# A change to a kernel

A Trainium2 kernel in raw Bass. Each change is traced through the code before it is run; then its result is given, and at the end why.

## The inputs

From the reference program:

~~~python
kernel_name = 'mk_decoder_preln_d1_seqx_r8_5bb291'
~~~

The reference program's inputs, by name, type and shape:

~~~text
x: float32 [8, 256, 128]
ctx_1024: float32 [8, 256, 128]
L0_attn_norm_w: float32 [128]
L0_attn_Wq: float32 [128, 1024]
L0_attn_Wkv: float32 [128, 2048]
L0_attn_Wout: float32 [1024, 128]
L0_attn_Wg: float32 [128, 16]
L0_ffn_Wg: float32 [128, 12]
L0_ffn_Wup: float32 [12, 128, 512]
L0_ffn_bup: float32 [12, 512]
L0_ffn_Wdown: float32 [12, 512, 128]
L0_ffn_bdown: float32 [12, 128]
~~~

## The kernel

This version passes the check below. Parts that the changes do not touch are left out, as marked.

~~~python
from contextlib import ExitStack
import numpy as np
import concourse.bass as bass
from concourse import mybir
F32 = mybir.dt.float32
F32R = mybir.dt.float32r
BF16 = mybir.dt.bfloat16
I32 = mybir.dt.int32
ALU = mybir.AluOpType
ACT = mybir.ActivationFunctionType
AX = mybir.AxisListType
P = 128
B, S, D = 8, 256, 128
T = S // P
NT = B * T
H, DH = 16, 64
# ... lines 17 to 36 left out
SCALE = DH ** -0.5
NEG = -3.0e38
FOUND = 3.0e38
LN_EPS = 1e-5
# ... lines 41 to 46 left out
    base = (np.arange(0, RD, 2, dtype=np.float32) + np.float32(0.4 * RD)) / np.float32(1.4 * RD)
    pos = np.arange(S, dtype=np.float32)
    scale = base[None, :] ** (pos / np.float32(512.0))[:, None]
    inv = np.float32(1.0) / np.float32(10000.0) ** (np.arange(half, dtype=np.float32) / np.float32(half))
    angle = pos[:, None] * inv[None, :]
    gamma = np.float32(1.0) - np.exp(np.linspace(np.log(1 / 32), np.log(1 / 512), RH)).astype(np.float32)
    decay = gamma.astype(np.float64)[None, :] ** np.arange(S)[:, None]
    sign = np.tile([-1.0, 1.0], half)
    out = []
    for s, g in ((scale, decay), (1.0 / scale, 1.0 / decay)):
        for f, w in ((np.cos(angle), np.ones(RD)), (np.sin(angle), sign)):
            t = np.repeat(f.astype(np.float64) * s, 2, axis=1) * w
            out.append((g[:, :, None] * t[:, None, :]).reshape(S, RH * RD))
    return np.stack(out).reshape(4, T, P, D).transpose(2, 0, 1, 3).astype(np.float32).copy()
def bc(ap, dim, n):
    shape = list(ap.shape)
    return ap.unsqueeze(dim).broadcast_to(shape[:dim] + [n] + shape[dim:])
def decoder(nc, x, ctx, norm_w, wq, wkv, wout, wg, f_wg, f_wup, f_bup, f_wdown, f_bdown, tables, out):
    with ExitStack() as stack:
        def sb(name, shape, dt=F32):
            return stack.enter_context(nc.sbuf_tensor(name, shape, dt))
        def bank(name):
            return stack.enter_context(nc.psum_tensor(name, [P, 512], F32))
        def sem(name):
            return stack.enter_context(nc.semaphore(name))
        x_all = sb("x_all", [P, NT, D])
        wq_sb = sb("wq_sb", [P, H * DH])
        wkv_sb = sb("wkv_sb", [P, 2 * H * DH])
        wout_sb = sb("wout_sb", [P, PAIRS, D])
        wg_sb = sb("wg_sb", [P, H])
        fwg_sb = sb("fwg_sb", [P, E])
        normw_sb = sb("normw_sb", [P, 1])
        tab = sb("tab", [P, 4, T, D])
        bup_sb = sb("bup_sb", [P, E, HC])
        bup_rows = sb("bup_rows", [E * HC, P])
        wqk_hi = sb("wqk_hi", [P, 2, H * DH], F32R)
        wqk_lo = sb("wqk_lo", [P, 2, H * DH], F32R)
        wv_hi = sb("wv_hi", [P, H * DH], F32R)
        wv_lo = sb("wv_lo", [P, H * DH], F32R)
        xT_hi = sb("xT_hi", [P, S], F32R)
        xT_lo = sb("xT_lo", [P, S], F32R)
        xN = sb("xN", [P, S])
        xN_hi = sb("xN_hi", [P, S], F32R)
        xN_lo = sb("xN_lo", [P, S], F32R)
        qk = sb("qk", [P, 2, S])
        ident = sb("ident", [P, P])
        ident16 = sb("ident16", [P, P], BF16)
        mask16 = sb("mask16", [P, 2, P], BF16)
        tri = sb("tri", [P, P])
        ones = sb("ones", [P, P])
        tri_r = sb("tri_r", [P, P], F32R)
        ones_r = sb("ones_r", [P, P], F32R)
# ... lines 99 to 108 stand in the diff
        gate = sb("gate", [P, T, H])
        v_sb = sb("v_sb", [P, T, H, DH])
        nmx = sb("nmx", [P, 2, 2, 2])
# ... lines 112 to 118 stand in the diff
        x2b = sb("x2b", [P, T, D])
        bst = sb("bst", [P, T, 6])
        bmv = sb("bmv", [P, T, 2])
        brs = sb("brs", [P, T])
        brs3 = sb("brs3", [P, T])
        xn2 = sb("xn2", [P, T, D])
        xc3 = sb("xc3", [P, T, D])
        xn3 = sb("xn3", [P, T, D])
        xn3T = sb("xn3T", [P, S])
        ctx_b = sb("ctx_b", [P, T, D])
        kq1 = sb("kq1", [P, T, D])
        kq2 = sb("kq2", [P, T, D])
        kt = sb("kt", [P, T, D])
        qt = sb("qt", [P, T, D])
        kv = sb("kv", [P, T, 2, HALF])
        sum4 = sb("sum4", [P, HALF // RD, 4])
        sum2 = sb("sum2", [P, HALF // RD, 2])
        prod = sb("prod", [P, 2, HALF])
        ret = sb("ret", [P, T, D])
        lg = sb("lg", [P, T, LGW])
        top = sb("top", [P, T, MAX8])
        pick = sb("pick", [P, T, MAX8])
        rep = sb("rep", [P, T, LGW])
        hit = sb("hit", [P, T, E])
        dl = sb("dl", [P, T, E])
        el = sb("el", [P, T, E])
        es = sb("es", [P, T])
        er = sb("er", [P, T])
        hit16 = sb("hit16", [P, T, E], BF16)
        tri16 = sb("tri16", [P, P], BF16)
        ones16 = sb("ones16", [P, P], BF16)
        hw = sb("hw", [P, T, E])
        cwb = sb("cwb", [P, T, E])
        region = sb("region", [P, E])
        filled = sb("filled", [P, E])
        place = sb("place", [P, T, E])
        slot1 = sb("slot1", [P, T, E])
        last3 = sb("last3", [P, T, MAX8])
        same = sb("same", [P, T, TOPK, E])
        samew = sb("samew", [P, T, TOPK, E])
        slot_i = sb("slot_i", [P, T, TOPK], I32)
        result_row = sb("result_row", [P, T, TOPK], I32)
        packed = sb("packed", [P, T, TOPK, ROW])
        padding = sb("padding", [P, PAD // P, ROW])
        count = sb("count", [P, E])
        steps256 = sb("steps256", [P, N // SLOTS])
        more = sb("more", [P, E, N // SLOTS])
        tiles_of = sb("tiles_of", [P, E])
        upto = sb("upto", [P, E, E])
        uptot = sb("uptot", [P, E, E])
        ends = sb("ends", [P, E])
        tau = sb("tau", [P, ROUNDS * DEPTH])
        real = sb("real", [P, ROUNDS * DEPTH])
        held = sb("held", [P, DEPTH])
        landed = sb("landed", [P, DEPTH], I32)
        past = sb("past", [P, LATE, E])
        moved = sb("moved", [P, LATE, E])
        eid = sb("eid", [P, LATE])
        rows = sb("rows", [P, LATE])
        whole = sb("whole", [P, E])
        begun = sb("begun", [P, E])
        ahead = sb("ahead", [P, E])
        used = sb("used", [P, E])
        base = sb("base", [P, E + 1])
        jump = sb("jump", [P, E])
        tau256 = sb("tau256", [P, LATE])
        first_plan = sb("first_plan", [P, 2, EARLY], I32)
        plan = sb("plan", [P, 2, LATE], I32)
        pad_row = sb("pad_row", [P, E], I32)
        wup_sb = sb("wup_sb", [P, DEPTH, HID])
        wdn_sb = sb("wdn_sb", [P, DEPTH, HC, D])
        row_i = sb("row_i", [P, DEPTH, HALVES], I32)
        weight = sb("weight", [P, DEPTH, HALVES])
        bdn_sb = sb("bdn_sb", [P, E, D])
        xg = sb("xg", [P, DEPTH, HALVES, ROW])
        wup_hi = sb("wup_hi", [P, 2, HID], F32R)
        wup_lo = sb("wup_lo", [P, 2, HID], F32R)
        xgT_hi = sb("xgT_hi", [P, 2, SLOTS], F32R)
        xgT_lo = sb("xgT_lo", [P, 2, SLOTS], F32R)
        with nc.sbuf_tensor("kv_hi", [P, T, 2, HALF], F32R) as kv_hi, nc.sbuf_tensor("kv_lo", [P, T, 2, HALF], F32R) as kv_lo:
            pass
        hT = sb("hT", [P, 2, HC, SLOTS])
        y_in = sb("y_in", [P, TOPK * FOUT * D])
        y_sb = sb("y_sb", [P, DEPTH, HALVES, D])
        y3 = [a[:, 0:TOPK * FOUT * D].rearrange("p (k n d) -> p k n d", k=TOPK, n=FOUT) for a in (
            wkv_sb, y_in,
            p_sb[:, :, :, :].rearrange("p a h k -> p (a h k)"), pT[:, :, :, :].rearrange("p a h k -> p (a h k)"))]
        kv_last = wkv_sb[:, :].rearrange("p (t a n) -> p t a n", t=T, a=2)
        spare = sb("spare", [P, 1])
        spare_p = sb("spare_p", [P, 3 + T * TOPK])
        sc = stack.enter_context(nc.psum_tensor("sc", [P, 3, 512], F32))
        zb = bank("zb")
# ... lines 211 to 216 stand in the diff
            return ob if b == B - 1 and half else xb
        def ffn_out(n):
            return ob if n > 1 and n % 2 == 0 else zb
        FIRST, OTHERS = slice(0, P), slice(P, H * DH)
        LAST_CHAIN = 3
        def score_bank(w, h):
            return 1 if h else 2 * w
        def score_place(w, h):
            return score_bank(w, h) - w
        ld_x, ld_xs, ld_wq, ld_wk, ld_wv, ld_wo, ld_n, ld_g, ld_tab, ld_bd, ld_ctx, stored = (
            sem(n) for n in ("ld_x", "ld_xs", "ld_wq", "ld_wk", "ld_wv", "ld_wo", "ld_n", "ld_g", "ld_tab", "ld_bd", "ld_ctx", "stored"))
        ld_e = [sem(f"ld_e{u}") for u in range(DEPTH)]
        ld_d = [sem(f"ld_d{u}") for u in range(DEPTH)]
        scattered = [sem(f"scattered{u}") for u in range(DEPTH)]
        dispatched, padded, ld_y = sem("dispatched"), sem("padded"), [sem(f"ld_y{c}") for c in range(NT // FOUT)]
        consts = sem("consts")
        consts_v = sem("consts_v")
        tables_ready = sem("tables_ready")
        pe_bup, a_bup, a_wqk = sem("pe_bup"), sem("a_bup"), sem("a_wqk")
        stat1 = sem("stat1")
        pe_S, pe_T, pe_PV, pe_Z, pe_XT, pe_G, pe_V, pe_OUT, pe_RET, pe_XN, pe_LG = (
            sem(n) for n in ("pe_S", "pe_T", "pe_PV", "pe_Z", "pe_XT", "pe_G", "pe_V", "pe_OUT",
                             "pe_RET", "pe_XN", "pe_LG"))
        v_nm, v_split, v_xlo, v_rg, v_norm, v_V, v_x1, v_x2, v_xn2, v_ret, v_xc3, v_xn3, v_lg, v_dl, v_xrn, v_chain = (
            sem(n) for n in ("v_nm", "v_split", "v_xlo", "v_rg", "v_norm", "v_V", "v_x1", "v_x2", "v_xn2", "v_ret", "v_xc3", "v_xn3",
                             "v_lg", "v_dl", "v_xrn", "v_chain"))
        a_P, a_PA, a_qk, a_hi_wv, a_PT, a_V, a_xT, a_xN, a_ge, a_xn3T, a_el = (
            sem(n) for n in ("a_P", "a_PA", "a_qk", "a_hi_wv", "a_PT", "a_V", "a_xT", "a_xN", "a_ge", "a_xn3T", "a_el"))
        a_kv, v_kv = sem("a_kv"), sem("v_kv")
        p_kv, p_q, p_sum, p_ret, p_pack, p_keep, p_cell, p_chain = (
            sem(n) for n in ("p_kv", "p_q", "p_sum", "p_ret", "p_pack", "p_keep", "p_cell", "p_chain"))
        pe_CNT, v_hit, v_filled, v_slot, v_pad, v_first, v_plan, v_fin = (sem(n) for n in ("pe_CNT", "v_hit", "v_filled", "v_slot", "v_pad", "v_first", "v_plan", "v_fin"))
        f_row = sem("f_row")
        f_T, f_hi, f_w, f_xg, f_up, f_gelu, f_dn, f_y, f_out = (
            sem(n) for n in ("f_T", "f_hi", "f_w", "f_xg", "f_up", "f_gelu", "f_dn", "f_y", "f_out"))
        xs = nc.dram_tensor("tokens_by_expert", (ROWS, ROW), F32, kind="Internal").ap()
        ys = nc.dram_tensor("results_by_token", (TOPK * N, D), F32, kind="Internal").ap()
        def at(b, per, k):
            if isinstance(b, tuple):
                return b[0] * per + (b[1] * per + k)
            return b * per + k
        def wait(eng, s, value):
            if not isinstance(value, int) or value > 0:
                eng.wait_ge(s, value)
        def back(b):
            return (b[0], b[1] - 1) if isinstance(b, tuple) else b - 1
        def after(b):
            return (b[0], b[1] + 1) if isinstance(b, tuple) else b + 1
        def tile_of(b, t):
            return (b[0] * T + (b[1] * T + t)) if isinstance(b, tuple) else b * T + t
        def lagged(cur, prev, s, lag):
            b = cur if s >= lag else prev
# ... lines 269 to 273 left out
        def _(sp):
            x_v = x.rearrange("b (t p) d -> p (b t) d", p=P)
            sp.dma_start(x_all[:, 0:T, :], x_v[:, 0:T, :]).then_inc(ld_x, 16)
            sp.dma_start(wkv_sb[:, 0:H * DH], wkv[:, 0:H * DH]).then_inc(ld_wk, 16)
            sp.dma_start(wkv_sb[:, H * DH:], wkv[:, H * DH:]).then_inc(ld_wv, 16)
            sp.dma_start(x_all[:, T:NT, :], x_v[:, T:NT, :]).then_inc(ld_xs, 16)
# ... lines 280 to 286 left out
            with sp.Fori(0, B - 1) as i:
                sp.wait_ge(p_kv, at((i, 1), T, 0))
# ... lines 289 to 323 left out
            for c in range(NT // FOUT):
# ... lines 325 to 328 left out
            for c in range(NT // FOUT):
# ... lines 330 to 332 left out
            sp.wait_ge(stored, 16 * (NT // FOUT))
# ... lines 334 to 336 left out
        def _(pool):
# ... lines 338 to 372 left out
            def rotate(b, link0, src, dst, which):
# ... lines 374 to 381 left out
                return pool.tensor_tensor(dst[:, :, :], kq1[:, :, :], kq2[:, :, :], ALU.add)
# ... lines 383 to 385 left out
            def outer(b):
# ... lines 387 to 389 left out
                for t in range(T):
                    products(t, kv).then_inc(p_kv, 1)
            def products(t, into):
                k = kt[:, t, :].rearrange("p (h d) -> p h d", h=RH)
                v = ctx_b[:, t, :].rearrange("p (h e) -> p h e", h=RH)
                o = into[:, t, :, :].rearrange("p a (h d e) -> p (a h) d e", d=RD, e=RD)
                return pool.tensor_tensor(o, bc(k, 3, RD), bc(v, 2, RD), ALU.mult)
            def retained(b, t):
                for half in range(2):
# ... lines 399 to 402 left out
                    pool.tensor_tensor(q4, pr[:, :, 0:4], pr[:, :, 4:8], ALU.add).then_inc(p_sum, 1)
                    pool.wait_ge(p_sum, at(b, 8, n + 1))
                    pool.tensor_tensor(q2, q4[:, :, 0:2], q4[:, :, 2:4], ALU.add).then_inc(p_sum, 1)
                    pool.wait_ge(p_sum, at(b, 8, n + 2))
                    pool.tensor_tensor(ret[:, t, half * 64:(half + 1) * 64], q2[:, :, 0], q2[:, :, 1], ALU.add).then_inc(p_ret, 1)
# ... lines 408 to 414 left out
            def pack(b):
                pool.wait_ge(v_xn3, at(b, 1, 1))
                wait(pool, dispatched, at(b, 16 * T * TOPK, 16))
                carry(0)
                for t in range(T):
                    ins = pool.tensor_copy(packed[:, t, :, 0:D], bc(xn3[:, t, :], 1, TOPK))
                ins.then_inc(p_pack, 1)
            def send(b, n):
                t, k = divmod(n, TOPK)
                pool.indirect_dma_start(
                    out=xs, out_offset=bass.IndirectOffsetOnAxis(ap=slot_i[:, t, k:k + 1], axis=0),
                    in_=packed[:, t, k, :], in_offset=None).then_inc(dispatched, 16)
            def begin(b):
                if b == B - 1:
                    pool.wait_ge(padded, E * 16)
                pool.wait_ge(v_slot, at(b, 1, 1))
                pool.wait_ge(p_pack, at(b, 1, 1))
                carry(1)
            def dispatch(b):
                begin(b)
                for n in range(T * TOPK):
                    send(b, n)
            def keep(b):
                pool.wait_ge(v_x2, at(b, 1, 1))
                carry(2)
                pool.tensor_copy(x_all[:, bass.ds(tile_of(b, 0), T), :], x2b[:, :, :]).then_inc(p_keep, 1)
            def first_half(b, cur):
                begin(b)
                send(b, 0)
                pool.wait_ge(v_norm, at(cur, PAIRS, 1))
                carry(4)
                send(b, 1)
                pool.wait_ge(v_nm, at(cur, PAIRS, 4))
                carry(5)
                send(b, 2)
            def batch(b, older):
                queries(b)
                if older is not None:
                    send(older, 3)
                for t in range(T):
                    retained(b, t)
                    if older is not None:
                        send(older, 4 + t)
                keep(b)
                pack(b)
                outer(after(b))
                first_half(b, after(after(b)))
            outer(0)
            batch(0, None)
            with pool.Fori(0, B - 3) as i:
                batch((i, 1), (i, 0))
            keys(B - 1, B - 2, 4)
            queries(B - 2, 8)
# ... lines 468 to 477 stand in the diff
                u = n % DEPTH
                pool.wait_ge(p_cell, n + 1)
                pool.wait_ge(f_y, n + 1)
                carry(3).then_inc(p_cell, 1)
                for a in range(HALVES):
                    pool.indirect_dma_start(
                        out=ys, out_offset=bass.IndirectOffsetOnAxis(ap=row_i[:, u, a:a + 1], axis=0),
                        in_=y_sb[:, u, a, :], in_offset=None,
                        bounds_check=TOPK * N - 1, oob_is_err=False).then_inc(scattered[u], 16)
            begin(B - 2)
            for n in range(3):
                send(B - 2, n)
            queries(B - 1)
            send(B - 2, 3)
            retained(B - 1, 0)
            scatter(0)
            send(B - 2, 4)
            keep(B - 1)
            send(B - 2, 5)
            scatter(1)
            pack(B - 1)
            dispatch(B - 1)
            for n in range(2, TILES):
                scatter(n)
        @block.scalar
        def _(act):
            act.dma_start(wq_sb[:, :], wq).then_inc(ld_wq, 16)
            act.dma_start(normw_sb[:, :], norm_w.rearrange("(p a) -> p a", a=1)).then_inc(ld_n, 16)
            act.dma_start(wg_sb[:, :], wg).then_inc(ld_g, 16)
            def high_q(c):
                act.activation(wqk_hi[:, 0, c], wq_sb[:, c], ACT.Copy, scale=SCALE).then_inc(a_wqk, 1)
            def high_k(c):
                act.activation(wqk_hi[:, 1, c], wkv_sb[:, c], ACT.Copy).then_inc(a_wqk, 1)
            def xT_out(b):
                act.wait_ge(pe_XT, at(b, 1, 1))
                act.activation(xN[:, :], zb[:, S:2 * S], ACT.Copy, scale=normw_sb[:, 0:1])
                act.activation(xN_hi[:, :], zb[:, S:2 * S], ACT.Copy, scale=normw_sb[:, 0:1]).then_inc(a_xN, 1)
            def next_x(b):
                act.wait_ge(v_xlo, at(b, 1, 1))
                if b != 0:
                    act.wait_ge(pe_Z, at(back(b), PAIRS, PAIRS))
                act.activation(xT_hi[:, :], xN_hi[:, :], ACT.Copy)
                act.activation(xT_lo[:, :], xN_lo[:, :], ACT.Copy).then_inc(a_xT, 1)
            def qk_out(b, s):
                act.wait_ge(pe_Z, at(b, PAIRS, s + 1))
                act.activation(qk[:, :, :].rearrange("p h j -> p (h j)"), zb[:, :], ACT.Copy).then_inc(a_qk, 1)
            def probs(b, s):
                act.wait_ge(v_nm, at(b, PAIRS, s + 1))
                w = s % 2
                for h in (1, 0):
                    k, n = score_bank(w, h), score_place(w, h)
                    act.activation(p_sb[:, w, h, 0:P], sc[:, k, S:S + P], ACT.Exp, bias=nmx[:, w, 0, n:n + 1],
                                   accum_out=total[:, w, 0, h:h + 1])
                    act.activation(p_sb[:, w, h, P:3 * P], sc[:, k, 0:S], ACT.Exp, bias=nmx[:, w, 1, n:n + 1],
                                   accum_out=total[:, w, 1, h:h + 1]).then_inc(a_PA if h else a_P, 1)
# ... lines 533 to 538 left out
            def v_out(b, n, src, t, half):
                act.wait_ge(pe_V, at(b, 4, n))
                act.activation(v_sb[:, t, half * 8:half * 8 + 8, 0:DH], src[:, :].rearrange("p (h d) -> p h d", h=8), ACT.Copy).then_inc(a_V, 1)
            def kv_high(b, t):
                act.wait_ge(p_kv, at(b, T, t + 1))
# ... lines 544 to 587 left out
            act.activation(wv_hi[:, :], wkv_sb[:, H * DH:], ACT.Copy).then_inc(a_hi_wv, 1)
# ... lines 589 to 639 left out
        def _(pe):
# ... lines 641 to 667 left out
            def scores(b, s):
# ... lines 669 to 673 left out
                for h in range(2):
                    if h:
                        wait(pe, a_PA, at(b, PAIRS, s))
                    pe.matmul(sc[:, score_bank(w, h), P:P + S].rearrange("p (a j) -> p a j", a=2), ident16[:, :],
                              mask16[:, :, :], start=True, stop=False, skip_group_check=True)
                pe.wait_ge(a_qk, at(b, PAIRS, s + 1))
                for t, o, n in ((1, 0, S), (0, S, P)):
                    for h in range(2):
                        r = slice(h * DH, (h + 1) * DH)
                        ins = pe.matmul(sc[:, score_bank(w, h), o:o + n], qk[r, 0, t * P:(t + 1) * P], qk[r, 1, 0:n],
                                        start=False, stop=(t == 0), skip_group_check=True)
                ins.then_inc(pe_S, 1)
            def turn(b, s):
# ... lines 687 to 697 left out
                for t in range(T):
                    ins = pe.transpose(tb[t][:, BLOCKS * P:], rg[:, s % 2, t, :], ident[:, :])
                ins.then_inc(pe_T, 1)
            def weigh(b, s):
# ... lines 702 to 706 left out
                for t in range(T):
                    for h in range(2):
                        ins = pe.matmul(ob[h * DH:(h + 1) * DH, t * P:S], v_sb[:, t, 2 * s + h, :],
# ... lines 710 to 723 left out
            def values(b, prev):
# ... lines 725 to 727 left out
                for n, (dst, t, half) in enumerate(plan):
# ... lines 729 to 737 left out
                    split_product(dst[:, :], (xT_hi[:, c], xT_lo[:, c]), (wv_hi[:, k], wv_lo[:, k]), True).then_inc(pe_V, 1)
# ... lines 739 to 750 left out
            def state(b, t, half):
# ... lines 752 to 759 left out
                if b == B - 1:
                    if n == 0:
                        pe.wait_ge(p_kv, at(b, T, T))
                    if t:
                        pe.matmul(o[:, :], ones[:, :], kv_last[:, 0, half, :], start=True, stop=False)
                    pe.matmul(o[:, :], tri[:, :], kv_last[:, t, half, :], start=(t == 0), stop=True).then_inc(pe_RET, 1)
# ... lines 766 to 899 left out
        def _(dve):
# ... lines 901 to 907 left out
            def rsqrt(link, out_, val, n):
                y, a, t = nwy[:, 0:n], nwa[:, 0:n], nwt[:, 0:n]
                link(dve.tensor_single_scalar(t.bitcast(I32), val.bitcast(I32), 1, ALU.logical_shift_right))
                link(dve.tensor_scalar(y.bitcast(I32), t.bitcast(I32), -1.0, MAGIC, ALU.mult, ALU.add))
                for k in range(3):
                    link(dve.scalar_tensor_tensor(a, y, -0.5, y, ALU.mult, ALU.mult))
                    link(dve.scalar_tensor_tensor(t, a, 1.0, val, ALU.mult, ALU.mult))
                    link(dve.scalar_tensor_tensor(y if k < 2 else out_, t, 1.5, y, ALU.add, ALU.mult))
            n1 = [0]
            def link1(ins):
                n1[0] += 1
                ins.then_inc(stat1, 1)
                dve.wait_ge(stat1, n1[0])
            def first_stats(a, z):
                for n in range(a, z):
                    ins = dve.bn_stats(st6[:, n, :], x_all[:, n, :])
                return ins
            def first_moments(a, z):
                for n in range(a, z):
                    ins = dve.bn_aggr(mv[:, n, :], st6[:, n, :])
                return ins
            def first_scale(a, z):
                link1(dve.tensor_scalar(ms[:, a:z], mv[:, a:z, 1], 1.0 + RMS_EPS, LN_EPS * RMS_EPS, ALU.mult, ALU.add))
                rsqrt(link1, rs1[:, a:z], ms[:, a:z], z - a)
            dve.wait_ge(ld_x, 16)
            link1(first_stats(0, T))
            link1(first_moments(0, T))
            first_scale(0, T)
            CHAIN = 50
            sent = [0]
            def chain(i=None):
                def link(ins, carry=False):
                    sent[0] += 1
                    ins.then_inc(v_chain, 1)
                    dve.wait_ge(v_chain, sent[0] if i is None else i * CHAIN + sent[0])
                    if carry:
                        dve.memset(spare[:, :], 0.0)
                return link
            def norm_in(b):
                wait(dve, pe_XT, at(b, 1, 0))
                for t in range(T):
                    n = tile_of(b, t)
                    ins = dve.tensor_scalar(xrn[:, t, :], x_all[:, bass.ds(n, 1), :].rearrange("p a d -> p (a d)"),
                                            mv[:, bass.ds(n, 1), 0], rs1[:, bass.ds(n, 1)], ALU.subtract, ALU.mult)
                ins.then_inc(v_xrn, 1)
            def maxima(b, s):
                dve.wait_ge(pe_S, at(b, PAIRS, s + 1))
                w = s % 2
                dve.tensor_reduce(nmx[:, w, 0, :], sc[:, w:w + 2, S:S + P], AX.X, ALU.max, negate=True)
                dve.tensor_reduce(nmx[:, w, 1, :], sc[:, w:w + 2, 0:S], AX.X, ALU.max, negate=True).then_inc(v_nm, 1)
            def x_low(b):
                dve.wait_ge(a_xN, at(b, 1, 1))
                dve.tensor_tensor(xN_lo[:, :], xN[:, :], xN_hi[:, :], ALU.subtract).then_inc(v_xlo, 1)
            def ratio(b, s, link):
                if s == 0:
                    dve.wait_ge(a_ge, at(b, 1, 1))
# ... lines 964 to 971 stand in the diff
                dve.tensor_tensor(oT[:, s, :, :], ob[:, 0:S].rearrange("p (t i) -> p t i", t=T),
                                  pT[:, s % 2, :, BLOCKS * P:], ALU.mult).then_inc(v_norm, 1)
            def v_out(b, n, src, t, half):
                dve.wait_ge(pe_V, at(b, 4, n))
                dve.tensor_copy(v_sb[:, t, half * 8:half * 8 + 8, 0:DH], src[:, :].rearrange("p (h d) -> p h d", h=8)).then_inc(v_V, 1)
            def centre(link, src, dst):
                for t in range(T):
                    ins = dve.bn_stats(bst[:, t, :], src[:, t, :])
                link(ins, carry=True)
                for t in range(T):
                    ins = dve.bn_aggr(bmv[:, t, :], bst[:, t, :])
                link(ins)
                for t in range(T):
# ... lines 985 to 992 stand in the diff
                                        xb[:, 0:S].rearrange("p (t d) -> p t d", t=T), ALU.add)
                ins.then_inc(v_x1, 1)
                dve.wait_ge(v_x1, at(b, 1, 1))
                centre(link, x1b, xn2).then_inc(v_xn2, 1)
            def kv_low(b, t):
                dve.wait_ge(a_kv, at(b, T, t + 1))
                dve.tensor_tensor(kv_lo[:, t, :, :], kv[:, t, :, :], kv_hi[:, t, :, :], ALU.subtract).then_inc(v_kv, 1)
            def read_state(b, t, half):
                n = 2 * t + half
                dve.wait_ge(pe_RET, at(b, 4, n + 1))
                if n == 0:
                    dve.wait_ge(p_q, at(b, 1, 1))
                if n >= 2:
                    dve.wait_ge(p_ret, at(b, 4, n - 1))
                q = qt[:, t, half * 64:(half + 1) * 64].rearrange("p (h d) -> p h d", h=8)
                dve.tensor_tensor(prod[:, half, :].rearrange("p (h e d) -> p h e d", h=8, e=RD),
                                  state_bank(b, half)[:, :].rearrange("p (h d e) -> p h e d", h=8, d=RD),
                                  bc(q, 2, RD), ALU.mult).then_inc(v_ret, 1)
            def add_state(t, half, link):
                link(dve.tensor_reduce(ret[:, t, half * 64:(half + 1) * 64], prod[:, half, :].rearrange("p (n d) -> p n d", d=RD), AX.X, ALU.add))
            def second_residual(b, link):
                dve.wait_ge(p_ret, at(b, 4, 4 if b != B - 1 else 2))
                for t in range(T):
                    ins = dve.scalar_tensor_tensor(x2b[:, t, :], ret[:, t, :], brs[:, t:t + 1], x1b[:, t, :], ALU.mult, ALU.add)
                ins.then_inc(v_x2, 1)
                dve.wait_ge(v_x2, at(b, 1, 1))
                centre(link, x2b, xc3).then_inc(v_xc3, 1)
            def scale_third():
                for t in range(T):
                    ins = dve.tensor_scalar(xn3[:, t, :], xc3[:, t, :], brs3[:, t:t + 1], None, ALU.mult)
                ins.then_inc(v_xn3, 1)
            def route_a(b, link):
                dve.wait_ge(pe_LG, at(b, 1, 1))
                dve.tensor_tensor(lg[:, :, 0:E], xb[:, 0:T * E].rearrange("p (t e) -> p t e", t=T),
                                  bc(brs3[:, :], 2, E), ALU.mult).then_inc(v_lg, 1)
                dve.wait_ge(consts_v, 3)
                dve.wait_ge(v_lg, at(b, 1, 1))
                for t in range(T):
                    ins = dve.max(top[:, t, :], lg[:, t, :])
                link(ins)
                dve.tensor_tensor(dl[:, :, :], lg[:, :, 0:E], bc(top[:, :, 0], 2, E), ALU.subtract).then_inc(v_dl, 1)
            def choose(link):
                link(dve.tensor_copy(pick[:, :, 0:TOPK], top[:, :, 0:TOPK]), carry=True)
                for t in range(T):
                    ins = dve.match_replace(rep[:, t, :], pick[:, t, :], lg[:, t, :], FOUND)
                link(ins)
                dve.tensor_single_scalar(hit16[:, :, :], rep[:, :, 0:E], FOUND, ALU.is_equal).then_inc(v_hit, 1)
                link(dve.tensor_single_scalar(hit[:, :, :], rep[:, :, 0:E], FOUND, ALU.is_equal))
            def route_b(b, link):
                dve.wait_ge(pe_CNT, at(b, 1, 1))
                link(dve.tensor_tensor(place[:, :, :], xb[:, 64:64 + T * E].rearrange("p (t e) -> p t e", t=T),
                                       bc(filled[:, :], 1, T), ALU.add))
                dve.tensor_tensor(slot1[:, :, :], place[:, :, :], hit[:, :, :], ALU.mult)
                dve.tensor_tensor(filled[:, :], filled[:, :], xb[:, 64 + T * E:64 + 3 * E], ALU.add).then_inc(v_filled, 1)
                dve.wait_ge(a_el, at(b, 1, 1))
                link(dve.tensor_tensor(hw[:, :, :], hit[:, :, :], el[:, :, :], ALU.mult))
                link(dve.tensor_reduce(es[:, :], hw[:, :, :], AX.X, ALU.add))
                link(dve.reciprocal(er[:, :], es[:, :]))
                dve.tensor_tensor(cwb[:, :, :], hw[:, :, :], bc(er[:, :], 2, E), ALU.mult)
            def route_c(b, link):
# ... lines 1053 to 1058 left out
                dve.tensor_scalar(slot_i[:, :, :], last3[:, :, 0:TOPK], -1.0, None, ALU.add)
                link(dve.tensor_tensor(same[:, :, :, :], bc(slot1[:, :, :], 2, TOPK), bc(last3[:, :, 0:TOPK], 3, E), ALU.is_equal))
                dve.tensor_copy(packed[:, :, :, D].bitcast(I32), result_row[:, :, :])
                link(dve.tensor_tensor(samew[:, :, :, :], same[:, :, :, :], bc(cwb[:, :, :], 2, TOPK), ALU.mult))
                dve.tensor_reduce(packed[:, :, :, D + 1], samew[:, :, :, :], AX.X, ALU.add).then_inc(v_slot, 1)
                link(dve.tensor_scalar(result_row[:, :, :], result_row[:, :, :], float(S), None, ALU.add))
# ... lines 1065 to 1131 left out
            dve.tensor_tensor(wv_lo[:, :], wkv_sb[:, H * DH:], wv_hi[:, :], ALU.subtract).then_inc(v_split, 1)
            dve.wait_ge(ld_xs, 16)
            n1[0] += 1
            first_stats(T, NT).then_inc(stat1, 1)
            step(0, None, None, None, 1, chain())
            dve.wait_ge(stat1, n1[0])
            link1(first_moments(T, NT))
            first_scale(T, NT)
# ... lines 1140 to 1146 left out
            def tile_ends(link, todo):
                link(dve.tensor_tensor(uptot[:, :, :], upto[:, :, :], bc(todo, 1, E), ALU.mult))
                link(dve.tensor_reduce(ends[:, :], uptot[:, :, :], AX.X, ALU.add))
            def tile_rows(link, total, n, table):
                link(dve.tensor_tensor(begun[:, :], total, ends[:, :], ALU.subtract))
                link(dve.scalar_tensor_tensor(base[:, 0:E], begun[:, :], float(SLOTS), region[:, :], ALU.mult, ALU.add))
                link(dve.tensor_tensor(jump[:, :], base[:, 1:E + 1], base[:, 0:E], ALU.subtract))
                link(dve.tensor_tensor(past[:, 0:n, :], bc(ends[:, :], 1, n), bc(tau[:, 0:n], 2, E), ALU.is_le))
                link(dve.tensor_tensor(moved[:, 0:n, :], past[:, 0:n, :], bc(jump[:, :], 1, n), ALU.mult))
                dve.tensor_reduce(eid[:, 0:n], past[:, 0:n, :], AX.X, ALU.add)
                link(dve.tensor_reduce(rows[:, 0:n], moved[:, 0:n, :], AX.X, ALU.add))
                dve.tensor_scalar(table[:, 1, :], eid[:, 0:n], float(E - 1), None, ALU.min)
                link(dve.tensor_tensor(rows[:, 0:n], rows[:, 0:n], tau256[:, 0:n], ALU.add))
                return dve.tensor_scalar(table[:, 0, :], rows[:, 0:n], base[:, 0:1], float(E * CAP), ALU.add, ALU.min)
            def early_plan(part, link):
                if part == 0:
                    link(dve.scalar_tensor_tensor(count[:, :], filled[:, :], float(1 - SLOTS), region[:, :], ALU.add, ALU.subtract))
                    link(dve.tensor_tensor(more[:, :, :], bc(count[:, :], 2, M), bc(steps256[:, :], 1, E), ALU.is_gt))
                    link(dve.tensor_reduce(whole[:, :], more[:, :, :], AX.X, ALU.add))
                if part == 1:
                    tile_ends(link, whole[:, :])
                    link(dve.tensor_tensor(ahead[:, :], ends[:, :], whole[:, :], ALU.subtract))
                    link(dve.tensor_scalar(ahead[:, :], ahead[:, :], -1.0, float(EARLY), ALU.mult, ALU.add))
                    link(dve.scalar_tensor_tensor(used[:, :], ahead[:, :], 0.0, whole[:, :], ALU.max, ALU.min))
                if part == 2:
                    tile_rows(link, whole[:, :], EARLY, first_plan).then_inc(v_first, 1)
            def late_plan(link):
                link(dve.tensor_tensor(count[:, :], filled[:, :], region[:, :], ALU.subtract))
                link(dve.tensor_tensor(more[:, :, :], bc(count[:, :], 2, M), bc(steps256[:, :], 1, E), ALU.is_gt))
                link(dve.tensor_reduce(whole[:, :], more[:, :, :], AX.X, ALU.add))
                link(dve.tensor_tensor(tiles_of[:, :], whole[:, :], used[:, :], ALU.subtract))
                tile_ends(link, tiles_of[:, :])
                tile_rows(link, whole[:, :], LATE, plan).then_inc(v_plan, 1)
            def tiles_held(link):
                link(dve.tensor_scalar(real[:, :], tau[:, :], ends[:, E - 1:E], None, ALU.is_lt))
                link(dve.tensor_reduce(held[:, :], real[:, :].rearrange("p (g u) -> p u g", u=DEPTH), AX.X, ALU.add))
                done = [len(range((EARLY + j) % DEPTH, EARLY, DEPTH)) for j in range(DEPTH)]
                for j, n in enumerate(done):
                    ins = dve.tensor_scalar(landed[:, j:j + 1], held[:, j:j + 1], float(n), float(HALVES * 16), ALU.add, ALU.mult)
                ins.then_inc(v_plan, 1)
            def tokens(n):
                u = n % DEPTH
                dve.wait_ge(f_hi, n + 1)
                dve.tensor_tensor(xgT_lo[:, n % 2, :], ffn_T[:, 0:SLOTS], xgT_hi[:, n % 2, :], ALU.subtract)
                dve.wait_ge(f_w, n + 1)
                dve.tensor_tensor(wup_lo[:, n % 2, :], wup_sb[:, u, :], wup_hi[:, n % 2, :], ALU.subtract).then_inc(f_xg, 1)
                if n >= DEPTH:
                    dve.wait_ge(scattered[u], n // DEPTH * 16 * HALVES)
                dve.tensor_copy(row_i[:, u, :], xg[:, u, :, D].bitcast(I32))
                dve.tensor_copy(weight[:, u, :], xg[:, u, :, D + 1]).then_inc(f_row, 1)
            def results(n):
                u = n % DEPTH
                table, k = (first_plan, n) if n < EARLY else (plan, n - EARLY)
                if n == 0:
                    dve.wait_ge(ld_bd, 16)
                x = dve.value_load(table[0:1, 1, k:k + 1], min_val=0, max_val=E - 1)
                dve.wait_ge(f_dn, n + 1)
                link(dve.tensor_tensor(y_sb[:, u, :, :], ffn_out(n)[:, 0:HALVES * D].rearrange("p (a d) -> p a d", a=HALVES),
                                  bdn_sb[:, bass.ds(x, 1), :].broadcast_to([P, HALVES, D]), ALU.add))
                for a in range(HALVES):
                    ins = dve.tensor_scalar(y_sb[:, u, a, :], y_sb[:, u, a, :], weight[:, u, a:a + 1], None, ALU.mult)
                ins.then_inc(f_y, 1)
            b = B - 1
# ... lines 1210 to 1217 stand in the diff
            dve.tensor_copy(pad_row[:, :], filled[:, :]).then_inc(v_pad, 1)
            first_residual(b, link)
            tokens(1)
            deviation(link, brs)
            read_state(b, 0, 0)
            read_state(b, 0, 1)
            tokens(2)
            results(0)
            for half in range(2):
                read_state(b, 1, half)
                dve.wait_ge(v_ret, at(b, 4, half + 3))
                add_state(1, half, link)
            second_residual(b, link)
            tokens(3)
            results(1)
            deviation(link, brs3)
            route_a(b, link)
            choose(link)
            scale_third()
            route_b(b, link)
            route_c(b, link)
            tokens(4)
            results(2)
            late_plan(link)
            for n in range(LAST_CHAIN, TILES):
                if LAST_CHAIN + 1 < n + 1 < TILES:
                    tokens(n + 1)
                if n > LAST_CHAIN:
                    results(n - 1)
                if n == EARLY:
                    tiles_held(link)
            results(TILES - 1)
            fin = [0]
            def linkp(ins):
                fin[0] += 1
                ins.then_inc(v_fin, 1)
                dve.wait_ge(v_fin, fin[0])
            dve.wait_ge(p_keep, B)
            for c in range(NT // FOUT):
                dve.wait_ge(ld_y[c], 16 * TOPK)
                n = slice(c * FOUT, (c + 1) * FOUT)
                for k in range(TOPK):
                    ins = dve.tensor_tensor(x_all[:, n, :], x_all[:, n, :], y3[c][:, k, :, :], ALU.add)
                    if k < TOPK - 1:
                        linkp(ins)
                ins.then_inc(f_out, 1)
_INS = ['x', 'ctx_1024', 'L0_attn_norm_w', 'L0_attn_Wq', 'L0_attn_Wkv', 'L0_attn_Wout', 'L0_attn_Wg', 'L0_ffn_Wg',
        'L0_ffn_Wup', 'L0_ffn_bup', 'L0_ffn_Wdown', 'L0_ffn_bdown']
def kernel(**inputs):
    import concourse.bacc as bacc
    from concourse.bass_utils import run_bass_kernel_spmd
    nc = bacc.Bacc("TRN2", target_bir_lowering=False, num_devices=1)
# ... lines 1270 to 1279 left out
~~~

## The check

Each version is built for the chip and then run in the instruction-level simulator with its race detector on. The run must end, and the outputs must be finite and agree with the reference within bounds. A version can fail by a data race, a semaphore race, a deadlock, NaN or inf, wrong values, a read of memory that it has not written, or a refusal by the build. The simulator fills memory that was never written with NaN and refuses most reads of bytes that still belong to an earlier tile. The race detector takes semaphore waits and drains, with what follows from them, as order. Queue order serves between TensorE's matmuls and transposes, except in the row-tile case below; on another engine it does not order a compute instruction's write after an earlier compute instruction's read, whatever the distance. It also counts as data races, when nothing orders them, two engines on one PSUM bank and 32-partition quadrant, reads included; two matmuls from different row tiles of one tiling mode into one bank and quadrant; and two Pool instructions in which different Q7 cores both read or both write the same 16 partitions, the cores being counted from each operand's start partition. A wait on an engine's compute instruction covers its earlier compute instructions. Most reads of SBUF or PSUM bytes last written under another tensor's name are refused, padding included.

## Change 1, to the kernel above

~~~diff
--- before.py
+++ after.py
@@ -99,10 +99,6 @@
         st6 = sb("st6", [P, NT, 6])
         mv = sb("mv", [P, NT, 2])
         rs1 = sb("rs1", [P, NT])
-        ms = sb("ms", [P, NT])
-        nwt = sb("nwt", [P, NT])
-        nwa = sb("nwa", [P, NT])
-        nwy = sb("nwy", [P, NT])
         xrn = sb("xrn", [P, T, D])
         gexp = sb("gexp", [P, T, H])
         gate1 = sb("gate1", [P, T, H])
@@ -112,7 +108,6 @@
         p_sb = sb("p_sb", [P, 2, 2, BLOCKS * P])
         pT = sb("pT", [P, 2, 2, (BLOCKS + 1) * P])
         total = sb("total", [P, 2, T, 2])
-        rr = sb("rr", [P, T, 2])
         rg = sb("rg", [P, 2, T, P])
         oT = sb("oT", [P, PAIRS, T, P])
         x1b = sb("x1b", [P, T, D])
@@ -211,6 +206,10 @@
         tb = [bank("tb_a"), bank("tb_b")]
         ob = bank("ob")
         xb = bank("xb")
+        small = sc[:, 1, 3 * P:]
+        ms, nwt, nwa, nwy = (small[:, n * NT:(n + 1) * NT] for n in range(4))
+        rr = small[:, 4 * NT:4 * NT + 2 * T].rearrange("p (t h) -> p t h", t=T)
+        var = small[:, 5 * NT:5 * NT + T]
         ffn_up = [[sc[:, 0, :], sc[:, 2, :]], tb]
         ffn_T = sc[:, 1, :]
         def state_bank(b, half):
@@ -468,10 +467,10 @@
             send(B - 3, 3)
             retained(B - 2, 0)
             send(B - 3, 4)
-            for t in range(T):
-                products(t, kv_last).then_inc(p_kv, 1)
+            products(0, kv_last).then_inc(p_kv, 1)
             retained(B - 2, 1)
             send(B - 3, 5)
+            products(1, kv_last).then_inc(p_kv, 1)
             keep(B - 2)
             pack(B - 2)
             def scatter(n):
@@ -964,8 +963,8 @@
                     link(dve.tensor_scalar(gate1[:, :, :], gexp[:, :, :], 1.0, None, ALU.add))
                     link(dve.reciprocal(gate[:, :, :], gate1[:, :, :]))
                 dve.wait_ge(a_P, at(b, PAIRS, s + 1))
-                link(dve.reciprocal(rr[:, :, :], total[:, s % 2, :, :]))
-                dve.tensor_tensor(rg[:, s % 2, :, :].rearrange("p t (h d) -> p t h d", h=2), bc(rr[:, :, :], 3, DH),
+                link(dve.reciprocal(rr, total[:, s % 2, :, :]))
+                dve.tensor_tensor(rg[:, s % 2, :, :].rearrange("p t (h d) -> p t h d", h=2), bc(rr, 3, DH),
                                   bc(gate[:, :, 2 * s:2 * s + 2], 3, DH), ALU.mult).then_inc(v_rg, 1)
             def scale_out(b, s):
                 dve.wait_ge(pe_PV, at(b, PAIRS, s + 1))
@@ -985,8 +984,8 @@
                     ins = dve.tensor_scalar(dst[:, t, :], src[:, t, :], bmv[:, t, 0:1], None, ALU.subtract)
                 return ins
             def deviation(link, dst):
-                link(dve.tensor_scalar(dst[:, :], bmv[:, :, 1], LN_EPS, None, ALU.add))
-                rsqrt(link, dst[:, :], dst[:, :], T)
+                link(dve.tensor_scalar(var, bmv[:, :, 1], LN_EPS, None, ALU.add))
+                rsqrt(link, dst[:, :], var, T)
             def first_residual(b, link):
                 dve.wait_ge(pe_OUT, at(b, 1, 1))
                 ins = dve.tensor_tensor(x1b[:, :, :], x_all[:, bass.ds(tile_of(b, 0), T), :],
@@ -1210,8 +1209,8 @@
             link = chain()
             for s in range(2, PAIRS):
                 step(b, b - 1, None, None, s, link)
-                if s < 5:
-                    early_plan(s - 2, link)
+                if s in (2, 3, 5):
+                    early_plan((2, 3, 5).index(s), link)
             for s in range(2):
                 step(None, b, None, b - 1, s, link)
             dve.wait_ge(v_filled, B)
~~~

### Trace

1. The hunks in order.
 - SBUF tensors `ms`, `nwt`, `nwa`, `nwy` ([P, 16] each) are removed.
 - SBUF tensor `rr` ([P, 2, 2]) is removed.
 - `small = sc[:, 1, 3 * P:]` is added: PSUM bank 1 of `sc`, columns 384 to 511. The four scratch arrays take 384 to 447, `rr` takes 448 to 451 and `var` takes 464 to 465.
 - Pool: `products(1, kv_last)` moves behind `retained(B - 2, 1)` and `send(B - 3, 5)`. It touches `wkv_sb` and `p_kv`.
 - `ratio`: `rr` is now a PSUM access pattern.
 - `deviation`: the variance goes to `var` in PSUM, and the result still goes to `dst` in SBUF.
 - DVE: `early_plan` parts 0, 1, 2 run at s = 2, 3, 5 instead of 2, 3, 4.

2. Do the byte ranges overlap? The score matmuls write `sc[:, score_bank(w, h), P:P + S]` (128 to 383), `0:256` and `256:384`. `maxima` reads columns 0 to 383, and so does `probs`. `ffn_T[:, 0:SLOTS]` ends at 256, since `y_sb` and `ffn_out` handle SLOTS as two halves of 128. Columns 384 and up are untouched by these, so no bytes are shared. `start=True` clears bits over the whole bank but not data (the Trainium skill, "PSUM"), so stored scratch values survive. In `small`, 4 * 16 = 64, the `rr` range 64:68 and the `var` range 80:82 all fit in 128 columns and are disjoint.

3. Is every new name written before it is read? `ms` is written by `tensor_scalar` in `first_scale`. `nwt` is written by the shift, `nwy` by the magic step, and `nwa` by the first multiply, each with a link. `rr` is written by `reciprocal`, and `var` by the first line of `deviation`. Each write comes before its read under the name `sc`, so no unwritten read arises.

4. Are the operands legal? All users are DVE, which may read and write PSUM. All dtypes are 4 bytes wide. `rg` takes `bc(rr, 3, DH)` from PSUM and `gate` from SBUF, which is one PSUM input. `rsqrt` is different: `scalar_tensor_tensor(a, y, -0.5, y, ...)` has y twice, and y is `nwy`. Then come `(t, a, 1.0, val)` with a = `nwa` and val = `ms` or `var`, and `(…, t, 1.5, y)` with `nwt` and `nwy`. All three have two PSUM tensor inputs. The Trainium skill's PSUM page says VectorE may take at most one, and that with two the chip reads the second as zeros and reports no error. On silicon `a` would be zero, `t` zero and the final product zero, so `rs1` would be wrong. Whether the builder refuses this, or the simulator models the zeros, is not shown. It is a real fault of uncertain form.

5. Bank 1 is shared with PE and ACT by quadrant, so ordering by bytes is not enough. `score_bank(w, 1)` is 1 for both w, so every pair s uses bank 1 for h = 1. Take b = 0, s = 0. `probs` runs h = 1 first and increments `a_PA` to 1, then runs h = 0 and increments `a_P` to 1. `ratio` waits `a_P >= 1`, so ACT has finished bank 1 for s = 0. DVE then writes `rr` in bank 1, waits for its own link, and reads `rr` for `rg`.

6. What may touch bank 1 at that time? PE `scores(0, 1)` waits `a_PA >= 1` before its h = 1 mask matmul with `start=True`. That increment comes before `a_P`, so it gives no order after `ratio(0, 0)`. The later matmuls wait `a_qk >= 2`, and `qk_out` waits only on `pe_Z`. None of these printed waits includes `v_rg`. Lines 669 to 673 of `scores` are left out, and so is the order inside the DVE step.

7. Can the order on DVE close this? There are two cases.
 - `maxima(0, 1)` comes before `ratio(0, 0)`. Then `v_nm` reaches 2 before `rr` is written, and ACT `probs(0, 1)`, whose only printed wait is `v_nm >= 2`, reads `sc[:, 1, S:S + P]` for h = 1 at once. DVE writes and reads `rr` in the same bank and quadrants with nothing between them.
 - `ratio(0, 0)` comes before `maxima(0, 1)`. ACT is then covered through `v_nm`. PE is not, because its scores for s = 1 must finish before `maxima` and are released by `a_PA`, which precedes the `a_P` that `ratio` waits for.
 
 A `v_rg` wait ahead of the next scores would close the second case. The printed lines around `sc` show none, and it would undo the purpose of having two w banks. A middle trip, such as s = 4 with s + 1 = 5, repeats this with counts 5 and 6. The last pair hands over to the next batch in the same way.

8. Is `deviation` safe in the tail? The tail runs `tokens(1)`, `deviation(link, brs)`, then the state reads and `tokens(2)`. `tokens(1)` increments `f_xg` to 2 after reading `ffn_T`, which is bank 1. That is the release that frees `ffn_T`, so PE transposes for tile 2 could fill bank 1 while DVE runs the eleven-instruction chain on `var`, `nwt`, `nwa` and `nwy` there. The PE waits are left out. In the batches, `deviation` likewise runs beside scores of another pair.

9. Startup: the first `first_scale(0, T)` comes early, before any `v_xrn`, hence before PE scores exist. The second, `first_scale(T, NT)`, follows `step(0, None, None, None, 1, chain())`. PE may by then be on later pairs, with the same exposure.

10. The moved Pool product: `p_kv` still rises by two for B - 1. PE waits `p_kv >= at(b, T, T)` = 16 before n == 0. `retained(B - 2, 1)` depends on DVE `v_ret` for batch B - 2, which reads the states of B - 2 and needs only `p_kv` up to 14. No cycle appears, and `products(1)` still reads `kt` and `ctx_b` before `queries(B - 1)`.

11. `early_plan` part 2 at s = 5: it reads `ends` and `whole` from parts 0 and 1, plus `region`. The number of links is unchanged and `sent` is counted at build time. `first_plan` is only delayed, and the printed `results(0)` reads it later on the same DVE after many waits. This closes.

12. Weighing: the SBUF total shrinks, and the Pool and plan moves look sound. The bank sharing of `rr` with scores and probabilities of the next pair meets no order whichever way DVE is arranged, and the detector counts two engines on one bank and quadrant even at disjoint columns. The two-PSUM-input form in `rsqrt` is the rival: a build refusal if the builder checks it, wrong values otherwise. The forecast is a PSUM bank race on bank 1 of `sc`.

Verdict before the run: it fails with a data race (chance of passing: 6 in 100).

### Result

The version was refused by the build.

~~~text
AssertionError: scalar_tensor_tensor: in0 and in1 cannot both be in PSUM; an instruction reads at most one non-scalar input from PSUM (copy one to SBUF first)
  line 898, in decoder: @block.vector
  line 934, in _: first_scale(0, T)
  line 930, in first_scale: rsqrt(link1, rs1[:, a:z], ms[:, a:z], z - a)
  line 912, in rsqrt: link(dve.scalar_tensor_tensor(a, y, -0.5, y, ALU.mult, ALU.mult))
~~~

## Trying a fix

Step 4 found it: the refused `scalar_tensor_tensor` at line 912 takes `y`, a slice of `nwy`, as in0 and in1. The next two forms in `rsqrt` share the slip. Scratch inside `st6` cures all three and steps 5 to 8's bank sharing.

~~~diff
--- before.py
+++ after.py
@@ -207,8 +207,8 @@
         ob = bank("ob")
         xb = bank("xb")
-        small = sc[:, 1, 3 * P:]
-        ms, nwt, nwa, nwy = (small[:, n * NT:(n + 1) * NT] for n in range(4))
-        rr = small[:, 4 * NT:4 * NT + 2 * T].rearrange("p (t h) -> p t h", t=T)
-        var = small[:, 5 * NT:5 * NT + T]
+        small = st6[:, :, :].rearrange("p n c -> p (n c)")
+        ms, nwt, nwa, nwy = (small[:, 6 * T + n * NT:6 * T + (n + 1) * NT] for n in range(4))
+        rr = small[:, 0:2 * T].rearrange("p (t h) -> p t h", t=T)
+        var = small[:, 2 * T:3 * T]
         ffn_up = [[sc[:, 0, :], sc[:, 2, :]], tb]
         ffn_T = sc[:, 1, :]
~~~

`st6` has 96 columns: `rr` and `var` take 0 to 5, the four arrays 12 to 75. The linked moments release 0 to 11 first; linked `rsqrt` calls and `first_moments(T, NT)` separate the arrays from the live statistics. No SBUF is added, and no scratch stays in PSUM. The risk is left-out use of `st6` or scratch while the later statistics are live, or a fault in the moved Pool product or `early_plan`. Passing is likely. Chance of passing: 80 in 100.

The patched version passed the check.

The run confirms that the check accepts the patched version with its scratch views in `st6`; it was not run on a chip. The patch cures the fault: no input of `rsqrt` is in PSUM, and the SBUF tensors that the change removed stay removed. It gives up the change's placement of scratch in PSUM. The bank race of steps 5 to 9 was never run. No run tested the Pool and `early_plan` moves alone.

## Why change 1 failed

The deciding rule is that a Vector instruction reads at most one non-scalar input from PSUM, as the message says and as the Trainium skill's PSUM page has it. Naming one tensor twice does not escape it. The shift and the magic step read one tensor each and are legal. Before the change, the scratch arrays were SBUF tensors made by `sb(...)`, so the limit did not touch them.

On a chip. The build refuses this version, so no program exists and nothing reaches a chip.

The trace in hindsight. Step 4 found the exact instruction and rule, then left it as "a real fault of uncertain form". Step 12 ranked it below the bank race. The refusal depends on no schedule, and `first_scale(0, T)` is built unconditionally, while a race can only appear once a program exists. The check counts a refusal by the build as a failure, which was enough to put that first.

Steps 5 to 7 found no order that protects `rr` against `scores`, although lines of `scores` and the DVE `step` are left out. Step 12 then stated this as settled. That race is likely, but was not run. The patched version does not have it, because all the scratch left bank 1, and the same holds for the exposure in steps 8 and 9.

Step 8 also miscounts: `deviation` links one instruction and `rsqrt` eleven (two, then three times three), so the chain is twelve.

To carry over. When scratch tensors move from SBUF to PSUM, list every Vector instruction that reads them and count its non-scalar PSUM inputs, the same tensor twice counting as two. Rank such a fixed operand violation above a race that needs a built program.
